# A change to a kernel

A Trainium2 kernel in raw Bass. Each change is traced through the code before it is run; then its result is given, and at the end why.

## The inputs

From the reference program:

~~~python
kernel_name = 'mk_conv_preact_d4_conv_nhwc256_r4_08f536'
~~~

The reference program's inputs, by name, type and shape:

~~~text
x: float32 [8, 16, 16, 64]
L0_conv_weight: float32 [144, 16, 16]
L0_conv_bias: float32 [16, 16]
L0_conv_gamma: float32 [16]
L0_conv_beta: float32 [16]
L0_conv_alpha: float32 [1]
L1_conv_Wq: float32 [64, 64]
L1_conv_Wk: float32 [64, 64]
L1_conv_Wv: float32 [64, 64]
L1_conv_w_lr: float32 [64]
L1_conv_w_forget: float32 [64]
L1_conv_w_eta: float32 [64]
L1_conv_w1_0: float32 [64, 128]
L1_conv_w2_0: float32 [128, 64]
L1_conv_w1_1: float32 [64, 128]
L1_conv_w2_1: float32 [128, 64]
L2_conv_W_qkv: float32 [192, 64]
L3_conv_in_w: float32 [64, 192]
L3_conv_in_b: float32 [192]
L3_conv_out_w: float32 [64, 64]
L3_conv_out_b: float32 [64]
L3_conv_gamma: float32 [64]
L3_conv_beta: float32 [64]
~~~

## The kernel

This version passes the check below. Parts that the changes do not touch are left out, as marked.

~~~python
from contextlib import ExitStack
import numpy as np
import concourse.bass as bass
from concourse import mybir
F32 = mybir.dt.float32
BF16 = mybir.dt.bfloat16
ALU = mybir.AluOpType
ACT = mybir.ActivationFunctionType
AX_X = mybir.AxisListType.X
B, H, W, C = 8, 16, 16, 64
BH, J = 2, 4
HW = H * W
POS = J * HW
NT = 2 * POS
P = 128
E1 = 128
NS = H
TOK = B * W
NK = 9
PADW = H + 6
NHD = 8
BANK = 512
GEPS = 1e-5
GC = 0.044715
GS = float(np.sqrt(2.0 / np.pi))
FILL = 1
GRAD_SCALE = 2.0 / (W * C)
MAX_LR = 0.1
CONST_COLS = {}
def _const_layout():
    at = 0
    for name, width in (("ident", P), ("pair_half", P), ("sum16", P), ("ones64", P), ("dup64", P), ("head_sel", BH * NHD),
                        ("center_d", C), ("block_j", J), ("half_sel", 2 * P), ("tok_sel", J * P), ("gate_scale", 2),
                        ("eps", 1)):
        CONST_COLS[name] = (at, at + width)
        at += width
    return at
NCONST = _const_layout()
PARAM_COLS = {}
def _param_layout():
    at = 0
    for name, width in (("conv_bias", 2), ("conv_gamma", 2), ("conv_beta", 2), ("conv_alpha", 1), ("wk", P), ("wv", P),
                        ("wq", P), ("gates", 6), ("mats_e", 3 * C), ("w1_0", E1), ("mats_d", 2 * E1), ("attn_q", P),
                        ("attn_k", P), ("attn_v", P), ("scan_w", 3 * P), ("scan_b", 3), ("out_w", P), ("out_b", 1),
                        ("ln_gamma", 1), ("ln_beta", 1)):
        PARAM_COLS[name] = (at, at + width)
        at += width
    return at
NPARAM = _param_layout()
def conv_attn_scan_kernel(nc, xs_d, band_d, const_d, param_d, out_d):
    ctx = ExitStack()
    with ctx:
        def sb(name, shape):
            return ctx.enter_context(nc.sbuf_tensor(name, shape, F32))
        sems = {}
        def sem(name):
            if name not in sems:
                sems[name] = ctx.enter_context(nc.semaphore(name))
            return sems[name]
        ps = ctx.enter_context(nc.psum_tensor("ps", [P, 8, BANK], F32))
        psf = ps[:, :, :].rearrange("p b n -> p (b n)")
        const = sb("const_sb", [P, NCONST])
        param = sb("param_sb", [P, NPARAM])
        def cst(name, rows=P):
            a, b = CONST_COLS[name]
            return const[0:rows, a:b]
        def par(name):
            a, b = PARAM_COLS[name]
            return param[:, a:b]
        ident = cst("ident")
        def carve(arena):
            at = [0]
            def take(*dims):
                n = int(np.prod(dims))
                flat = arena[:, at[0]:at[0] + n]
                at[0] += n
                if len(dims) == 1:
                    return flat
                names = "abc"[:len(dims)]
                return flat.rearrange(f"p ({' '.join(names)}) -> p {' '.join(names)}", **dict(zip(names, dims)))
            return take
        arena_conv = sb("arena_conv", [P, 1536 + 1056 + 2048])
        arena_mem = sb("arena_mem", [P, 3 * 512 * 3 + 512 * 6])
# ... lines 84 to 109 left out
        vbd = sb("vbd", [P, NS * TOK])
        ktok = sb("ktok", [P, NS * P])
        gates = sb("gates", [6, POS])
# ... lines 113 to 118 left out
        keep_now = sb("keep_now", [P, 12])
        lrn = sb("lrn", [P, NS])
        lrh = sb("lrh", [P, NS])
        we = mem_cols(3, 8 * C)
        w10 = mem_cols(J * E1)
        wd = mem_cols(3, J * E1)
# ... lines 125 to 128 left out
        act_u = sb("act_u", [P, 2, P])
# ... lines 130 to 136 left out
        z_g = sb("z_g", [P, 2, P])
        h1bd = sb("h1bd", [P, P])
        h1mv = sb("h1mv", [P, P])
        rbd = sb("rbd", [P, P])
        dhbd = sb("dhbd", [P, P])
        dz = sb("dz", [P, 2, P])
        u_tok = sb("u_tok", [P, 2, P])
        dz_tok = sb("dz_tok", [P, 2, P])
        k_fbd = mem_cols(BANK)
        h1_fbd = mem_cols(BANK)
        r_fbd = mem_cols(BANK)
        dh_fbd = mem_cols(BANK)
# ... lines 149 to 165 left out
        SW, SH = B * W, H * W
# ... lines 167 to 184 left out
        def seq_w(buf, lo, hi):
            return buf[:, :].rearrange("p (b w s) -> p b s w", b=B, w=W)[:, lo:hi, 1:H + 1, :]
        def seq_h(buf, lo, hi):
            return buf[:, :].rearrange("p (h w s) -> p s h w", h=H, w=W)[:, 1 + lo:1 + hi, :, :]
        def bhw(ap, n=B):
            return ap.rearrange("p (b h w) -> p b h w", b=n, h=H)
        def halves(buf_cols, b2):
            return buf_cols.rearrange("p (j g w) -> p j g w", j=J, g=BH)[64 * b2:64 * b2 + 64, :, b2, :]
        block = ctx.enter_context(nc.Block())
        @block.sync
        def _(sp):
            sp.dma_start(xs[:, :, :], xs_d).then_inc(sem("x_in"), 16)
            sp.dma_start(const[:, :], const_d).then_inc(sem("const_in"), 16)
            sp.dma_start(band[:, :], band_d).then_inc(sem("band_in"), 16)
            sp.dma_start(param[:, :], param_d).then_inc(sem("param_in"), 16)
            for q in range(2):
                sp.wait_ge(sem("xo_ready"), q + 1)
                sp.dma_start(out_d[:, q, :, :], xo[:, q, :, :]).then_inc(sem("out_done"), 16)
            sp.wait_ge(sem("out_done"), 32)
        @block.gpsimd
        def _(pool):
            pool.memset(inv512[:, :], 1.0 / 512.0).then_inc(sem("inv512_set"), 1)
            pool.memset(xpad[:, :, :, :], 0.0).then_inc(sem("xpad_zero"), 1)
            pool.memset(zero[:, :], 0.0).then_inc(sem("zero_set"), 1)
            pool.memset(kbd[:, :], 0.0).then_inc(sem("bd_zero"), 1)
            pool.memset(vbd[:, :], 0.0).then_inc(sem("bd_zero"), 1)
            pool.memset(h1bd[:, :], 0.0).then_inc(sem("bd_zero"), 1)
            pool.memset(rbd[:, :], 0.0).then_inc(sem("bd_zero"), 1)
            pool.memset(dhbd[:, :], 0.0).then_inc(sem("bd_zero"), 1)
            pool.memset(kpad[:, :, :, :], 0.0).then_inc(sem("kv_zero"), 1)
            pool.memset(vpad[:, :, :, :], 0.0).then_inc(sem("kv_zero"), 1)
            pool.wait_ge(sem("const_in"), 16)
            pool.wait_ge(sem("coef_ready"), 1)
            pool.wait_ge(sem("ktok_ready"), 1)
            with pool.Fori(0, NS) as t:
                pool.wait_ge(sem("g10"), t + 1)
                pool.wait_ge(sem("ktok_ready"), 1)
                pool.tensor_tensor(k_fbd[:, :].rearrange("p (j n) -> p j n", j=J),
                                   ktok[:, bass.ts(t, P)].unsqueeze(1).broadcast_to([P, J, P]),
                                   cst("block_j").unsqueeze(2).broadcast_to([P, J, P]), ALU.mult).then_inc(sem("k_fbd"), 1)
                pool.wait_ge(sem("h1_ready"), t + 1)
                pool.wait_ge(sem("v_ready"), 2)
                pool.tensor_tensor(h1mv[:, :], h1bd[:, :], vbd[:, bass.ts(t, P)], ALU.subtract).then_inc(sem("h1mv"), 1)
                pool.tensor_copy(keep_now[:, 0:8], keep_e[:, bass.ts(t, 8)]).then_inc(sem("keep_now"), 1)
                pool.tensor_copy(keep_now[:, 8:12], keep_d[:, bass.ts(t, J)]).then_inc(sem("keep_now"), 1)
                pool.wait_ge(sem("keep_now"), 2 * t + 2)
                for m, s in ((2, "w21_new"), (1, "w11_new"), (0, "w20_new")):
                    pool.wait_ge(sem(s), t + 1)
                    pool.tensor_tensor(qe[:, m, :].rearrange("p (b d) -> p b d", b=8),
                                       we[:, m, :].rearrange("p (b d) -> p b d", b=8),
                                       keep_now[:, 0:8].unsqueeze(2).broadcast_to([P, 8, C]),
                                       ALU.mult).then_inc(sem("q_e"), 1)
                pool.wait_ge(sem("w10_new"), t + 1)
                pool.tensor_tensor(q10[:, :].rearrange("p (j e) -> p j e", j=J), w10[:, :].rearrange("p (j e) -> p j e", j=J),
                                   keep_now[:, 8:12].unsqueeze(2).broadcast_to([P, J, E1]),
                                   ALU.mult).then_inc(sem("q_10"), 1)
            pool.wait_ge(sem("hf_done"), 2)
            for buf, n in ((lam_w, H), (in_w, H), (lam_h, B), (in_h, B)):
                pool.memset(buf[:, :].rearrange("p (n s) -> p n s", s=n + 1)[:, :, 0], 0.0).then_inc(sem("scan_zero"), 1)
        @block.scalar
        def _(act):
# ... lines 246 to 248 left out
            act.wait_ge(sem("gvar0"), 1)
            act.activation(gst[:, 3, :], gst[:, 2, :], ACT.Sqrt, bias=cst("eps")).then_inc(sem("gstd0"), 1)
            act.wait_ge(sem("cvar"), 1)
            act.activation(csm[:, 2, :], csm[:, 1, :], ACT.Sqrt, bias=cst("eps")).then_inc(sem("cstd"), 1)
            act.wait_ge(sem("caff"), 1)
            for m in range(2):
# ... lines 255 to 257 left out
            act.wait_ge(sem("x1_tp"), 1)
            act.activation(xc[:, :], psf[:, 2 * BANK:4 * BANK], ACT.Copy).then_inc(sem("x1_ready"), 1)
            act.wait_ge(sem("nvar"), 1)
            act.activation(nsm[:, 2, :], nsm[:, 1, :], ACT.Sqrt, bias=cst("eps")).then_inc(sem("nstd"), 1)
            for n, raw in ((0, kraw), (1, qraw)):
                act.wait_ge(sem("kq_done"), n + 1)
# ... lines 264 to 270 left out
            for b2 in range(BH):
                act.activation(vbd[:, :].rearrange("p (t j g w) -> p g t j w", t=NS, j=J, g=BH)[64 * b2:64 * b2 + 64, b2],
                               psf[64 * b2:64 * b2 + 64, 6 * BANK:8 * BANK].rearrange("p (j t w) -> p t j w", j=J, t=NS),
                               ACT.Copy).then_inc(sem("v_ready"), 1)
            act.wait_ge(sem("gate_done"), 1)
            act.activation(gates[:, :], psf[0:6, 0:POS], ACT.Sigmoid).then_inc(sem("gate_sig"), 1)
            act.preload_act_table_set("gelu_apprx_tanh_and_others")
            with act.Fori(0, NS) as t:
                def hidden(i, done, ready, kept):
                    act.wait_ge(sem(done), t + 1)
                    act.activation(act_u[:, i, :], ps[:, 4, P * i:P * i + P], ACT.Gelu_apprx_tanh).then_inc(sem(ready), 1)
                    act.activation(z_sq[:, i, :], ps[:, 4, P * i:P * i + P], ACT.Square)
                    act.activation(z_cp[:, i, :], ps[:, 4, P * i:P * i + P], ACT.Copy).then_inc(sem(kept), 1)
                def tanhs(i, y, th, t2):
                    act.wait_ge(sem(y), t + 1)
                    act.activation(z_t[:, i, :], z_y[:, i, :], ACT.Tanh, scale=GS * GC).then_inc(sem(th), 1)
                    act.wait_ge(sem(th), t + 1)
                    act.activation(z_t2[:, i, :], z_t[:, i, :], ACT.Square).then_inc(sem(t2), 1)
                def turned(m, bank, tp, cp):
                    act.wait_ge(sem(tp), t + 1)
                    act.activation(wd[:, m, :], ps[:, bank, :], ACT.Copy).then_inc(sem(cp), 1)
                def token_rows(out, col, tp, done):
                    act.wait_ge(sem(tp), t + 1)
                    act.activation(out, ps[:, 6, col:col + P], ACT.Copy).then_inc(sem(done), 1)
                hidden(0, "z0_done", "u0_ready", "z0_kept")
                token_rows(u_tok[:, 0, :], 0, "u0_tp", "u0_tok")
                tanhs(0, "y0", "tanh0", "t2_0")
                hidden(1, "z1_done", "u1_ready", "z1_kept")
                turned(0, 6, "w20_tp", "w20_d")
                token_rows(u_tok[:, 1, :], P, "u1_tp", "u1_tok")
                tanhs(1, "y1", "tanh1", "t2_1")
                token_rows(dz_tok[:, 1, :], 2 * P, "dz1_tp", "dz1_tok")
                token_rows(dz_tok[:, 0, :], 3 * P, "dz0_tp", "dz0_tok")
                turned(2, 6, "w21_tp", "w21_d")
                turned(1, 7, "w11_tp", "w11_d")
            act.wait_ge(sem("wm_tp"), 1)
            act.activation(w10m[:, :], ps[:, 4, 0:E1], ACT.Copy, scale=1.0 / B)
            act.activation(w11m[:, :], ps[:, 4, E1:2 * E1], ACT.Copy).then_inc(sem("wm_ready"), 1)
            for i in range(2):
                for n in range(4):
                    act.wait_ge(sem("zf_done"), 4 * i + n + 1)
                    act.activation(uf[:, n * BANK:(n + 1) * BANK], ps[:, n, :], ACT.Gelu_apprx_tanh).then_inc(sem("uf_ready"), 1)
            act.wait_ge(sem("nvar"), 2)
            act.activation(nsm[:, 2, :], nsm[:, 1, :], ACT.Sqrt, bias=cst("eps")).then_inc(sem("nstd"), 1)
            act.wait_ge(sem("aqkv_done"), 1)
            act.activation(aq[:, :], psf[:, 0:2 * BANK], ACT.Copy).then_inc(sem("aq_ready"), 1)
            act.wait_ge(sem("kv_zero"), 2)
            act.wait_ge(sem("aqkv_done"), 3)
            act.activation(vpad[:, :, 3:3 + H, 3:3 + W], bhw(psf[:, 4 * BANK:6 * BANK], J), ACT.Copy).then_inc(sem("av_ready"), 1)
            act.wait_ge(sem("sub_ready"), 1)
            act.activation(att[:, :, :], att[:, :, :], ACT.Exp, scale=float((C // NHD) ** -0.5)).then_inc(sem("exp_done"), 1)
            act.wait_ge(sem("att_ready"), 1)
            for n in range(NK):
                if n >= 2:
                    act.wait_ge(sem("att_tp"), n - 1)
                act.activation(attx[n % 2][:, :].rearrange("p (h d) -> p h d", d=C // NHD),
                               att[:, n, :].unsqueeze(2).broadcast_to([P, P, C // NHD]), ACT.Copy).then_inc(sem("attx_ready"), 1)
            act.wait_ge(sem("nvar"), 3)
            act.activation(nsm[:, 2, :], nsm[:, 1, :], ACT.Sqrt, bias=cst("eps")).then_inc(sem("nstd"), 1)
            act.wait_ge(sem("scan_zero"), 4)
            act.wait_ge(sem("nbias_set"), 1)
# ... lines 332 to 357 left out
        def _(dve):
            linked = [0]
            def link(ins):
                linked[0] += 1
                ins.then_inc(sem("dve_link"), 1)
                dve.wait_ge(sem("dve_link"), linked[0])
# ... lines 364 to 370 left out
            def group_cols(row):
                return gst[:, row, :].rearrange("p (b g) -> p b g", b=B).unsqueeze(3).broadcast_to([P, B, C // 2, 2])
# ... lines 373 to 388 left out
            link(dve.tensor_tensor(csm[:, 3, :], csm[:, 0, :], csm[:, 0, :], ALU.mult))
            dve.tensor_tensor(csm[:, 1, :], csm[:, 1, :], csm[:, 3, :], ALU.subtract).then_inc(sem("cvar"), 1)
            dve.wait_ge(sem("cstd"), 1)
            link(dve.reciprocal(csm[:, 2, :], csm[:, 2, :]))
# ... lines 393 to 396 left out
            dve.tensor_scalar(alpha_n[:, :], par("conv_alpha"), -1.0, None, ALU.mult)
            dve.tensor_scalar(csm[:, 6:8, :], csm[:, 4:6, :], -1.0, None, ALU.mult).then_inc(sem("caff"), 1)
            for m in range(2):
                dve.wait_ge(sem("relu"), m + 1)
# ... lines 401 to 403 left out
            def group_norm(n):
                for j in range(J):
                    dve.bn_stats(nst[:, j, :], xc[:, j * HW:(j + 1) * HW]).then_inc(sem("bn_part"), 1)
                dve.wait_ge(sem("bn_part"), J * (n + 1))
                for j in range(J):
                    last = dve.bn_aggr(nmv[:, j, :], nst[:, j, :])
                link(last)
                link(dve.tensor_tensor(nsm[:, 4, :], nmv[:, :, 0], nmv[:, :, 0], ALU.mult))
                dve.tensor_copy(nsm[:, 6, :], nmv[:, :, 0])
                dve.tensor_tensor(nsm[:, 7, :], nsm[:, 4, :], nmv[:, :, 1], ALU.add).then_inc(sem("npart"), 1)
                dve.wait_ge(sem("ngroup"), n + 1)
                link(dve.tensor_copy(nsm[:, 0:2, :], ps[:, 7, 0:2 * J].rearrange("p (s j) -> p s j", s=2)))
                link(dve.tensor_tensor(nsm[:, 3, :], nsm[:, 0, :], nsm[:, 0, :], ALU.mult))
                dve.tensor_tensor(nsm[:, 1, :], nsm[:, 1, :], nsm[:, 3, :], ALU.subtract).then_inc(sem("nvar"), 1)
                dve.wait_ge(sem("nstd"), n + 1)
                link(dve.reciprocal(nsm[:, 5, :], nsm[:, 2, :]))
                for j in range(J):
                    dve.tensor_scalar(xn[:, j * HW:(j + 1) * HW], xc[:, j * HW:(j + 1) * HW], nsm[:, 0, j:j + 1],
                                      nsm[:, 5, j:j + 1], ALU.subtract, ALU.mult).then_inc(sem("xn_ready"), 1)
            dve.wait_ge(sem("x1_ready"), 1)
            group_norm(0)
            for m, new, turned in ((0, "w20_new", None), (1, "w11_new", "w11_d"), (2, "w21_new", "w21_d")):
                dve.tensor_copy(we[:, m, :].rearrange("p (b d) -> p b d", b=8),
                                par("mats_e")[:, m * C:(m + 1) * C].unsqueeze(1).broadcast_to([P, 8, C])).then_inc(sem(new), 1)
                if turned:
                    dve.tensor_copy(wd[:, m, :].rearrange("p (j e) -> p j e", j=J),
                                    par("mats_d")[:, (m - 1) * E1:m * E1].unsqueeze(1).broadcast_to([P, J, E1]))\
                       .then_inc(sem(turned), 1)
            dve.tensor_copy(w10[:, :].rearrange("p (j e) -> p j e", j=J), par("w1_0").unsqueeze(1).broadcast_to([P, J, E1]))\
               .then_inc(sem("w10_new"), 1)
            for n in range(2):
# ... lines 435 to 458 left out
            dve.tensor_copy(lrn[:, :], ps[:, 7, 384:384 + NS])
            dve.tensor_scalar(lrh[:, :], ps[:, 7, 384:384 + NS], 0.5, None, ALU.mult).then_inc(sem("coef_ready"), 1)
            dve.wait_ge(sem("coef_ready"), 1)
            dve.wait_ge(sem("ktok_tp"), 1)
            dve.tensor_tensor(ktok[:, :].rearrange("p (t n) -> p t n", t=NS),
                              psf[:, 2 * BANK:6 * BANK].rearrange("p (t n) -> p t n", t=NS),
                              lrh[:, :].unsqueeze(2).broadcast_to([P, NS, P]), ALU.mult).then_inc(sem("ktok_ready"), 1)
            dve.wait_ge(sem("m_zero"), 3)
            dve.wait_ge(sem("g10"), 1)
            dve.wait_ge(sem("v_ready"), 2)
            with dve.Fori(0, NS) as t:
                def mom_scale(m, done):
                    if m < 3:
                        v = ps[:, m, :].rearrange("p (b d) -> p b d", b=8)
                        dve.tensor_tensor(v, v, eta_e[:, bass.ts(t, 8)].unsqueeze(2).broadcast_to([P, 8, C]), ALU.mult)\
                           .then_inc(sem(done), 1)
                    else:
                        v = ps[:, 3, :].rearrange("p (j e) -> p j e", j=J)
                        dve.tensor_tensor(v, v, eta_d[:, bass.ts(t, J)].unsqueeze(2).broadcast_to([P, J, E1]), ALU.mult)\
                           .then_inc(sem(done), 1)
                def arg(i, kept, y):
                    dve.wait_ge(sem(kept), t + 1)
                    dve.scalar_tensor_tensor(z_y[:, i, :], z_sq[:, i, :], 1.0 / GC, z_cp[:, i, :], ALU.add, ALU.mult)\
                       .then_inc(sem(y), 1)
                def slope(i, t2, s1, s2, g):
                    dve.wait_ge(sem(t2), t + 1)
                    dve.scalar_tensor_tensor(z_s1[:, i, :], z_t2[:, i, :], -1.0, z_cp[:, i, :], ALU.add, ALU.mult).then_inc(sem(s1), 1)
                    dve.wait_ge(sem(s1), t + 1)
                    dve.scalar_tensor_tensor(z_s2[:, i, :], z_sq[:, i, :], 1.0 / (3.0 * GC), z_s1[:, i, :], ALU.add, ALU.mult)\
                       .then_inc(sem(s2), 1)
                    dve.wait_ge(sem(s2), t + 1)
                    dve.scalar_tensor_tensor(z_g[:, i, :], z_s2[:, i, :], -3.0 * GC * GS, z_t[:, i, :], ALU.mult, ALU.add)\
                       .then_inc(sem(g), 1)
                def by_pair(out, col, tp, done, scale):
                    dve.wait_ge(sem(tp), t + 1)
                    dve.scalar_tensor_tensor(out[:, :].rearrange("p (j n) -> p j n", j=J),
                                             ps[:, 7, col:col + P].unsqueeze(1).broadcast_to([P, J, P]), scale,
                                             cst("block_j").unsqueeze(2).broadcast_to([P, J, P]), ALU.mult, ALU.mult)\
                       .then_inc(sem(done), 1)
                def updated(m, grad, q, q_at, done):
                    dve.wait_ge(sem(grad), t + (1 if m < 3 else 2))
                    dve.wait_ge(sem(q), q_at)
                    if m < 3:
                        dve.tensor_tensor(we[:, m, :], ps[:, m, :], qe[:, m, :], ALU.add).then_inc(sem(done), 1)
                    else:
                        dve.tensor_tensor(w10[:, :], ps[:, 3, :], q10[:, :], ALU.add).then_inc(sem(done), 1)
                mom_scale(2, "m21_scaled")
                mom_scale(1, "m11_scaled")
                dve.wait_ge(sem("h1_ps"), t + 1)
                for b2 in range(BH):
                    last = dve.tensor_tensor(halves(h1bd[:, :], b2), halves(ps[:, 5, 0:P], b2),
                                             halves(kbd[:, bass.ts(t, P)], b2), ALU.add)
                last.then_inc(sem("h1_ready"), 1)
                arg(0, "z0_kept", "y0")
                mom_scale(0, "m20_scaled")
                by_pair(h1_fbd, 0, "h1_tp", "h1_fbd", lrh[:, bass.ds(t, 1)])
                arg(1, "z1_kept", "y1")
                mom_scale(3, "m10_scaled")
                dve.wait_ge(sem("h1mv"), t + 1)
                dve.wait_ge(sem("h2_ps"), t + 1)
                for b2 in range(BH):
                    last = dve.tensor_tensor(halves(rbd[:, :], b2), halves(ps[:, 5, P:2 * P], b2), halves(h1mv[:, :], b2), ALU.add)
                last.then_inc(sem("r_ready"), 1)
                slope(1, "t2_1", "s1_1", "s2_1", "g_1")
                dve.wait_ge(sem("g_1"), t + 1)
                dve.wait_ge(sem("du1_done"), t + 1)
                dve.scalar_tensor_tensor(dz[:, 1, :], z_g[:, 1, :], 1.0, ps[:, 4, 2 * P:3 * P], ALU.add, ALU.mult).then_inc(sem("dz1_ready"), 1)
                by_pair(r_fbd, P, "r_tp", "r_fbd", lrn[:, bass.ds(t, 1)])
                dve.wait_ge(sem("r_ready"), t + 1)
                dve.wait_ge(sem("dh1_ps"), t + 1)
                for b2 in range(BH):
                    last = dve.scalar_tensor_tensor(halves(dhbd[:, :], b2), halves(ps[:, 5, 2 * P:3 * P], b2), 0.5,
                                                    halves(rbd[:, :], b2), ALU.mult, ALU.add)
                last.then_inc(sem("dh1_ready"), 1)
                slope(0, "t2_0", "s1_0", "s2_0", "g_0")
                dve.wait_ge(sem("g_0"), t + 1)
                dve.wait_ge(sem("du0_done"), t + 1)
                dve.scalar_tensor_tensor(dz[:, 0, :], z_g[:, 0, :], 1.0, ps[:, 4, 3 * P:4 * P], ALU.add, ALU.mult).then_inc(sem("dz0_ready"), 1)
                by_pair(dh_fbd, 2 * P, "dh1_tp", "dh_fbd", lrn[:, bass.ds(t, 1)])
                updated(2, "g21", "q_e", 3 * t + 1, "w21_new")
                updated(1, "g11", "q_e", 3 * t + 2, "w11_new")
                updated(3, "g10", "q_10", t + 1, "w10_new")
                updated(0, "g20", "q_e", 3 * t + 3, "w20_new")
            dve.wait_ge(sem("w10_new"), NS + 1)
            dve.wait_ge(sem("w20_new"), NS + 1)
            dve.tensor_reduce(wms[:, :, :], we[:, :, :].rearrange("p m (b d) -> p m d b", b=8), AX_X, ALU.add)
            link(dve.tensor_reduce(w10s[:, :], w10[:, :].rearrange("p (j e) -> p e j", j=J), AX_X, ALU.add))
            dve.tensor_scalar(w11s[:, :, :], wms[:, 1, :].unsqueeze(1).broadcast_to([P, 2, C]), 1.0 / B, None, ALU.mult)
            dve.tensor_scalar(wme[:, :, :], wms[:, :, :], 1.0 / B, None, ALU.mult).then_inc(sem("wm_sum"), 1)
            dve.wait_ge(sem("hf_done"), 1)
            link(dve.tensor_tensor(hf[:, :], psf[:, 4 * BANK:6 * BANK], qt[:, :], ALU.add))
# ... lines 550 to 559 left out
            def shifted(buf, n):
                dy, dx = 3 * (n // 3), 3 * (n % 3)
                return buf[:, :, dy:dy + H, dx:dx + W]
# ... lines 563 to 569 left out
            dve.tensor_tensor(att[:, :, :], s_all.rearrange("p (k n) -> p k n", k=NK),
                              mx[:, :].unsqueeze(1).broadcast_to([P, NK, P]), ALU.subtract).then_inc(sem("sub_ready"), 1)
            dve.wait_ge(sem("exp_done"), 1)
            link(dve.tensor_reduce(rs[:, :], att[:, :, :].rearrange("p k n -> p n k"), AX_X, ALU.add))
# ... lines 574 to 615 left out
        def _(pe):
# ... lines 617 to 643 left out
            def norm_group(n):
                pe.wait_ge(sem("npart"), n + 1)
                pe.matmul(ps[:, 7, 0:2 * J], cst("pair_half"), nsm[:, 6:8, :].rearrange("p s j -> p (s j)"), start=True, stop=True)\
                  .then_inc(sem("ngroup"), 1)
# ... lines 648 to 650 left out
            def project(bank, w, src):
                for n in range(2):
                    mm = pe.matmul(ps[:, bank + n, :], w, src[:, n * BANK:(n + 1) * BANK], start=True, stop=True)
                return mm
            project(0, par("wk"), xn).then_inc(sem("kq_done"), 1)
            project(2, par("wq"), xn).then_inc(sem("kq_done"), 1)
# ... lines 657 to 673 left out
            pe.wait_ge(sem("vals"), 1)
            pe.wait_ge(sem("v_ready"), 2)
            for i, gate in ((0, 2), (1, 1)):
                for b2 in range(BH):
# ... lines 678 to 692 left out
            with pe.Fori(0, NS) as t:
                def per_pair(bank, col, w, x):
                    for j in range(J):
                        mm = pe.matmul(ps[:, bank, col + 32 * j:col + 32 * j + 32], w[:, P * j:P * j + P],
                                       x[:, 32 * j:32 * j + 32], start=True, stop=True)
                    return mm
                def turn(bank, col, x):
                    return pe.transpose(ps[:, bank, col:col + P], x, ident)
                def turn_weights(bank, m):
                    for j in range(J):
                        mm = turn(bank, P * j, we[:, m, P * j:P * j + P])
                    return mm
                def keep_warm(bank):
                    for _ in range(FILL):
                        pe.matmul(ps[:, bank, :], zero_bf[:, 0:P], zero_bf[:, :], start=True, stop=True)
                keep_warm(4)
                pe.wait_ge(sem("w10_new"), t + 1)
                for j in range(J):
                    mm = pe.matmul(ps[:, 4, 32 * j:32 * j + 32], w10[:, P * j:P * j + P], kbd[:, bass.ds(t * P + 32 * j, 32)],
                                   start=True, stop=True)
                mm.then_inc(sem("z0_done"), 1)
                keep_warm(5)
                pe.wait_ge(sem("w20_new"), t + 1)
                pe.wait_ge(sem("u0_ready"), t + 1)
                per_pair(5, 0, we[:, 0, :], act_u[:, 0, :]).then_inc(sem("h1_ps"), 1)
                pe.wait_ge(sem("w21_d"), t + 1)
                turn(6, 0, act_u[:, 0, :]).then_inc(sem("u0_tp"), 1)
                pe.wait_ge(sem("z0_kept"), t + 1)
                keep_warm(4)
                pe.wait_ge(sem("w11_d"), t + 1)
                pe.wait_ge(sem("h1_ready"), t + 1)
                per_pair(4, P, wd[:, 1, :], h1bd).then_inc(sem("z1_done"), 1)
                turn(7, 0, h1bd[:, :]).then_inc(sem("h1_tp"), 1)
                pe.wait_ge(sem("u0_tok"), t + 1)
                turn_weights(6, 0).then_inc(sem("w20_tp"), 1)
                keep_warm(5)
                pe.wait_ge(sem("u1_ready"), t + 1)
                per_pair(5, P, we[:, 2, :], act_u[:, 1, :]).then_inc(sem("h2_ps"), 1)
                pe.wait_ge(sem("w20_d"), t + 1)
                turn(6, P, act_u[:, 1, :]).then_inc(sem("u1_tp"), 1)
                pe.wait_ge(sem("z1_kept"), t + 1)
                keep_warm(4)
                pe.wait_ge(sem("r_ready"), t + 1)
                per_pair(4, 2 * P, wd[:, 2, :], rbd).then_inc(sem("du1_done"), 1)
                pe.wait_ge(sem("h1_fbd"), t + 1)
                turn(7, P, rbd[:, :]).then_inc(sem("r_tp"), 1)
                keep_warm(5)
                pe.wait_ge(sem("dz1_ready"), t + 1)
                per_pair(5, 2 * P, we[:, 1, :], dz[:, 1, :]).then_inc(sem("dh1_ps"), 1)
                pe.wait_ge(sem("u1_tok"), t + 1)
                turn(6, 2 * P, dz[:, 1, :]).then_inc(sem("dz1_tp"), 1)
                pe.wait_ge(sem("m21_scaled"), t + 1)
                pe.wait_ge(sem("r_fbd"), t + 1)
                pe.matmul(ps[:, 2, :], u_tok[:, 1, :], r_fbd[:, :], start=False, stop=False, skip_group_check=True).then_inc(sem("g21"), 1)
                pe.wait_ge(sem("dh1_ready"), t + 1)
                per_pair(4, 3 * P, wd[:, 0, :], dhbd).then_inc(sem("du0_done"), 1)
                turn(7, 2 * P, dhbd[:, :]).then_inc(sem("dh1_tp"), 1)
                pe.wait_ge(sem("dz1_tok"), t + 1)
                pe.wait_ge(sem("m11_scaled"), t + 1)
                pe.matmul(ps[:, 1, :], dz_tok[:, 1, :], h1_fbd[:, :], start=False, stop=False, skip_group_check=True).then_inc(sem("g11"), 1)
                pe.wait_ge(sem("dz0_ready"), t + 1)
                turn(6, 3 * P, dz[:, 0, :]).then_inc(sem("dz0_tp"), 1)
                pe.wait_ge(sem("m10_scaled"), t + 1)
                pe.wait_ge(sem("k_fbd"), t + 1)
                pe.wait_ge(sem("dz0_tok"), t + 1)
                for j in range(J):
                    mm = pe.matmul(ps[:, 3, P * j:P * j + P], k_fbd[:, P * j:P * j + P], dz_tok[:, 0, :], start=False, stop=False,
                                   skip_group_check=True)
                mm.then_inc(sem("g10"), 1)
                pe.wait_ge(sem("m20_scaled"), t + 1)
                pe.wait_ge(sem("dh_fbd"), t + 1)
                pe.matmul(ps[:, 0, :], u_tok[:, 0, :], dh_fbd[:, :], start=False, stop=False, skip_group_check=True).then_inc(sem("g20"), 1)
                pe.wait_ge(sem("w21_new"), t + 2)
                turn_weights(6, 2).then_inc(sem("w21_tp"), 1)
                pe.wait_ge(sem("w11_new"), t + 2)
                turn_weights(7, 1).then_inc(sem("w11_tp"), 1)
            pe.wait_ge(sem("wm_sum"), 1)
            pe.matmul(ps[:, 4, 0:E1], cst("dup64"), w10s[:, :], start=True, stop=True)
            pe.transpose(ps[:, 4, E1:2 * E1], w11s[:, :, :].rearrange("p g d -> p (g d)"), ident).then_inc(sem("wm_tp"), 1)
            pe.wait_ge(sem("wm_ready"), 1)
            def up(w, src, i):
                for n in range(4):
                    bh, half = n // 2, n % 2
                    if i:
                        pe.wait_ge(sem("uf_ready"), 4 * i)
                    pe.matmul(ps[:, n, :], w[64 * bh:64 * bh + 64, :], src[64 * bh:64 * bh + 64, half * BANK:(half + 1) * BANK],
                              start=True, stop=True).then_inc(sem("zf_done"), 1)
            def down(w, bank, i):
                for n in range(4):
                    bh, half = n // 2, n % 2
                    pe.wait_ge(sem("uf_ready"), 4 * i + n + 1)
                    mm = pe.matmul(ps[64 * bh:64 * bh + 64, bank + half, :], w, uf[:, n * BANK:(n + 1) * BANK], start=True, stop=True)
                mm.then_inc(sem("hf_done"), 1)
# ... lines 786 to 791 left out
            pe.wait_ge(sem("xn_ready"), 2 * J)
            project(0, par("attn_q"), xn).then_inc(sem("aqkv_done"), 1)
            project(2, par("attn_k"), xn).then_inc(sem("aqkv_done"), 1)
            project(4, par("attn_v"), xn).then_inc(sem("aqkv_done"), 1)
            pe.wait_ge(sem("aq_ready"), 1)
            pe.wait_ge(sem("ak_ready"), 1)
# ... lines 798 to 803 left out
            def turn_att(n):
                if n >= 2:
                    pe.wait_ge(sem("pv_ready"), n - 1)
                a0 = (2 if n % 2 else 0) * BANK
                pe.wait_ge(sem("attx_ready"), n + 1)
                for i in range(8):
                    mm = pe.transpose(psf[:, a0 + i * P:a0 + (i + 1) * P], attx[n % 2][:, i * P:(i + 1) * P], ident)
                mm.then_inc(sem("att_tp"), 1)
# ... lines 812 to 851 left out
    def put(name, value):
        a, b = CONST_COLS[name]
        v = np.asarray(value, np.float32).reshape(-1, b - a)
        c[:v.shape[0], a:b] = v
# ... lines 856 to 865 left out
    half = np.zeros((6, 2, BH, 64), np.float32)
# ... lines 867 to 878 left out
def _block_diag(m):
    out = np.zeros((2 * m.shape[0], 2 * m.shape[1]), np.float32)
    out[:m.shape[0], :m.shape[1]] = m
    out[m.shape[0]:, m.shape[1]:] = m
    return out
def kernel(x, L0_conv_weight, L0_conv_bias, L0_conv_gamma, L0_conv_beta, L0_conv_alpha, L1_conv_Wq, L1_conv_Wk, L1_conv_Wv,
# ... lines 885 to 896 left out
    def put(name, value):
        a, b = PARAM_COLS[name]
        blk[:, a:b] = np.asarray(value).reshape(P, b - a)
    def rows16(v):
        return np.repeat(np.asarray(v).reshape(2, 8), 16, axis=1).T
    def twice(m):
        return np.concatenate([np.asarray(m)] * 2, axis=0)
    put("conv_bias", np.asarray(L0_conv_bias).reshape(2, P).T)
# ... lines 905 to 910 left out
    put("gates", _block_diag(np.stack([np.asarray(L1_conv_w_lr), np.asarray(L1_conv_w_forget), np.asarray(L1_conv_w_eta)], axis=1)))
    put("mats_e", np.concatenate([np.asarray(L1_conv_w2_0), np.asarray(L1_conv_w1_1).T, np.asarray(L1_conv_w2_1)], axis=1))
    put("w1_0", twice(L1_conv_w1_0))
    put("mats_d", twice(np.concatenate([np.asarray(L1_conv_w1_1), np.asarray(L1_conv_w2_1).T], axis=1)))
    wqkv = np.asarray(L2_conv_W_qkv).reshape(3, C, C)
    for n, name in enumerate(("attn_q", "attn_k", "attn_v")):
        put(name, _block_diag(wqkv[n].T))
# ... lines 918 to 928 left out
    args = [nc.dram_tensor(n, a.shape, F32, kind="ExternalInput").ap() for n, a in arrays.items()]
    out = nc.dram_tensor("out", (P, 2, J, P), F32, kind="ExternalOutput").ap()
# ... lines 931 to 935 left out
~~~

## The check

Each version is built for the chip and then run in the instruction-level simulator with its race detector on. The run must end, and the outputs must be finite and agree with the reference within bounds. A version can fail by a data race, a semaphore race, a deadlock, NaN or inf, wrong values, a read of memory that it has not written, or a refusal by the build. The simulator fills memory that was never written with NaN and refuses most reads of bytes that still belong to an earlier tile. The race detector takes semaphore waits and drains, with what follows from them, as order. Queue order serves between TensorE's matmuls and transposes, except in the row-tile case below; on another engine it does not order a compute instruction's write after an earlier compute instruction's read, whatever the distance. It also counts as data races, when nothing orders them, two engines on one PSUM bank and 32-partition quadrant, reads included; two matmuls from different row tiles of one tiling mode into one bank and quadrant; and two Pool instructions in which different Q7 cores both read or both write the same 16 partitions, the cores being counted from each operand's start partition. A wait on an engine's compute instruction covers its earlier compute instructions. Most reads of SBUF or PSUM bytes last written under another tensor's name are refused, padding included.

## Change 1, to the kernel above

~~~diff
--- before.py
+++ after.py
@@ -23,7 +23,7 @@
 GEPS = 1e-5
 GC = 0.044715
 GS = float(np.sqrt(2.0 / np.pi))
-FILL = 1
+FILL = (2, 0, 0, 2)
 GRAD_SCALE = 2.0 / (W * C)
 MAX_LR = 0.1
 CONST_COLS = {}
@@ -40,7 +40,7 @@
 def _param_layout():
     at = 0
     for name, width in (("conv_bias", 2), ("conv_gamma", 2), ("conv_beta", 2), ("conv_alpha", 1), ("wk", P), ("wv", P),
-                        ("wq", P), ("gates", 6), ("mats_e", 3 * C), ("w1_0", E1), ("mats_d", 2 * E1), ("attn_q", P),
+                        ("wq", P), ("gates", 6), ("mats_e", 3 * C), ("w1_0", E1), ("attn_q", P),
                         ("attn_k", P), ("attn_v", P), ("scan_w", 3 * P), ("scan_b", 3), ("out_w", P), ("out_b", 1),
                         ("ln_gamma", 1), ("ln_beta", 1)):
         PARAM_COLS[name] = (at, at + width)
@@ -137,6 +137,8 @@
         z_g = sb("z_g", [P, 2, P])
         h1bd = sb("h1bd", [P, P])
         h1mv = sb("h1mv", [P, P])
+        h1_tok = sb("h1_tok", [P, P])
+        spread_h1 = sb("spread_h1", [P, J])
         rbd = sb("rbd", [P, P])
         dhbd = sb("dhbd", [P, P])
         dz = sb("dz", [P, 2, P])
@@ -222,22 +224,31 @@
                 pool.tensor_tensor(k_fbd[:, :].rearrange("p (j n) -> p j n", j=J),
                                    ktok[:, bass.ts(t, P)].unsqueeze(1).broadcast_to([P, J, P]),
                                    cst("block_j").unsqueeze(2).broadcast_to([P, J, P]), ALU.mult).then_inc(sem("k_fbd"), 1)
-                pool.wait_ge(sem("h1_ready"), t + 1)
-                pool.wait_ge(sem("v_ready"), 2)
-                pool.tensor_tensor(h1mv[:, :], h1bd[:, :], vbd[:, bass.ts(t, P)], ALU.subtract).then_inc(sem("h1mv"), 1)
                 pool.tensor_copy(keep_now[:, 0:8], keep_e[:, bass.ts(t, 8)]).then_inc(sem("keep_now"), 1)
                 pool.tensor_copy(keep_now[:, 8:12], keep_d[:, bass.ts(t, J)]).then_inc(sem("keep_now"), 1)
-                pool.wait_ge(sem("keep_now"), 2 * t + 2)
-                for m, s in ((2, "w21_new"), (1, "w11_new"), (0, "w20_new")):
-                    pool.wait_ge(sem(s), t + 1)
+                pool.tensor_tensor(spread_h1[:, :], cst("block_j"), lrh[:, bass.ds(t, 1)].broadcast_to([P, J]),
+                                   ALU.mult).then_inc(sem("keep_now"), 1)
+                pool.wait_ge(sem("keep_now"), 3 * t + 3)
+                def kept_part(m, new):
+                    pool.wait_ge(sem(new), t + 1)
                     pool.tensor_tensor(qe[:, m, :].rearrange("p (b d) -> p b d", b=8),
                                        we[:, m, :].rearrange("p (b d) -> p b d", b=8),
                                        keep_now[:, 0:8].unsqueeze(2).broadcast_to([P, 8, C]),
                                        ALU.mult).then_inc(sem("q_e"), 1)
+                kept_part(2, "w21_new")
+                pool.wait_ge(sem("h1_ready"), t + 1)
+                pool.wait_ge(sem("v_ready"), 2)
+                pool.tensor_tensor(h1mv[:, :], h1bd[:, :], vbd[:, bass.ts(t, P)], ALU.subtract).then_inc(sem("h1mv"), 1)
+                kept_part(1, "w11_new")
+                kept_part(0, "w20_new")
                 pool.wait_ge(sem("w10_new"), t + 1)
                 pool.tensor_tensor(q10[:, :].rearrange("p (j e) -> p j e", j=J), w10[:, :].rearrange("p (j e) -> p j e", j=J),
                                    keep_now[:, 8:12].unsqueeze(2).broadcast_to([P, J, E1]),
                                    ALU.mult).then_inc(sem("q_10"), 1)
+                pool.wait_ge(sem("h1_tok"), t + 1)
+                pool.tensor_tensor(h1_fbd[:, :].rearrange("p (j n) -> p j n", j=J),
+                                   h1_tok[:, :].unsqueeze(1).broadcast_to([P, J, P]),
+                                   spread_h1[:, :].unsqueeze(2).broadcast_to([P, J, P]), ALU.mult).then_inc(sem("h1_fbd"), 1)
             pool.wait_ge(sem("hf_done"), 2)
             for buf, n in ((lam_w, H), (in_w, H), (lam_h, B), (in_h, B)):
                 pool.memset(buf[:, :].rearrange("p (n s) -> p n s", s=n + 1)[:, :, 0], 0.0).then_inc(sem("scan_zero"), 1)
@@ -289,20 +300,21 @@
                 def turned(m, bank, tp, cp):
                     act.wait_ge(sem(tp), t + 1)
                     act.activation(wd[:, m, :], ps[:, bank, :], ACT.Copy).then_inc(sem(cp), 1)
-                def token_rows(out, col, tp, done):
+                def token_rows(out, bank, col, tp, done):
                     act.wait_ge(sem(tp), t + 1)
-                    act.activation(out, ps[:, 6, col:col + P], ACT.Copy).then_inc(sem(done), 1)
+                    act.activation(out, ps[:, bank, col:col + P], ACT.Copy).then_inc(sem(done), 1)
                 hidden(0, "z0_done", "u0_ready", "z0_kept")
-                token_rows(u_tok[:, 0, :], 0, "u0_tp", "u0_tok")
+                turned(1, 7, "w11_tp", "w11_d")
+                token_rows(u_tok[:, 0, :], 6, 0, "u0_tp", "u0_tok")
                 tanhs(0, "y0", "tanh0", "t2_0")
                 hidden(1, "z1_done", "u1_ready", "z1_kept")
                 turned(0, 6, "w20_tp", "w20_d")
-                token_rows(u_tok[:, 1, :], P, "u1_tp", "u1_tok")
+                token_rows(h1_tok[:, :], 7, 0, "h1_tp", "h1_tok")
                 tanhs(1, "y1", "tanh1", "t2_1")
-                token_rows(dz_tok[:, 1, :], 2 * P, "dz1_tp", "dz1_tok")
-                token_rows(dz_tok[:, 0, :], 3 * P, "dz0_tp", "dz0_tok")
+                token_rows(u_tok[:, 1, :], 7, P, "u1_tp", "u1_tok")
                 turned(2, 6, "w21_tp", "w21_d")
-                turned(1, 7, "w11_tp", "w11_d")
+                token_rows(dz_tok[:, 1, :], 6, 2 * P, "dz1_tp", "dz1_tok")
+                token_rows(dz_tok[:, 0, :], 6, 3 * P, "dz0_tp", "dz0_tok")
             act.wait_ge(sem("wm_tp"), 1)
             act.activation(w10m[:, :], ps[:, 4, 0:E1], ACT.Copy, scale=1.0 / B)
             act.activation(w11m[:, :], ps[:, 4, E1:2 * E1], ACT.Copy).then_inc(sem("wm_ready"), 1)
@@ -422,13 +434,9 @@
                                       nsm[:, 5, j:j + 1], ALU.subtract, ALU.mult).then_inc(sem("xn_ready"), 1)
             dve.wait_ge(sem("x1_ready"), 1)
             group_norm(0)
-            for m, new, turned in ((0, "w20_new", None), (1, "w11_new", "w11_d"), (2, "w21_new", "w21_d")):
+            for m, new in ((0, "w20_new"), (1, "w11_new"), (2, "w21_new")):
                 dve.tensor_copy(we[:, m, :].rearrange("p (b d) -> p b d", b=8),
                                 par("mats_e")[:, m * C:(m + 1) * C].unsqueeze(1).broadcast_to([P, 8, C])).then_inc(sem(new), 1)
-                if turned:
-                    dve.tensor_copy(wd[:, m, :].rearrange("p (j e) -> p j e", j=J),
-                                    par("mats_d")[:, (m - 1) * E1:m * E1].unsqueeze(1).broadcast_to([P, J, E1]))\
-                       .then_inc(sem(turned), 1)
             dve.tensor_copy(w10[:, :].rearrange("p (j e) -> p j e", j=J), par("w1_0").unsqueeze(1).broadcast_to([P, J, E1]))\
                .then_inc(sem("w10_new"), 1)
             for n in range(2):
@@ -480,12 +488,14 @@
                     dve.wait_ge(sem(kept), t + 1)
                     dve.scalar_tensor_tensor(z_y[:, i, :], z_sq[:, i, :], 1.0 / GC, z_cp[:, i, :], ALU.add, ALU.mult)\
                        .then_inc(sem(y), 1)
-                def slope(i, t2, s1, s2, g):
+                def slope_1(i, t2, s1):
                     dve.wait_ge(sem(t2), t + 1)
                     dve.scalar_tensor_tensor(z_s1[:, i, :], z_t2[:, i, :], -1.0, z_cp[:, i, :], ALU.add, ALU.mult).then_inc(sem(s1), 1)
+                def slope_2(i, s1, s2):
                     dve.wait_ge(sem(s1), t + 1)
                     dve.scalar_tensor_tensor(z_s2[:, i, :], z_sq[:, i, :], 1.0 / (3.0 * GC), z_s1[:, i, :], ALU.add, ALU.mult)\
                        .then_inc(sem(s2), 1)
+                def slope_3(i, s2, g):
                     dve.wait_ge(sem(s2), t + 1)
                     dve.scalar_tensor_tensor(z_g[:, i, :], z_s2[:, i, :], -3.0 * GC * GS, z_t[:, i, :], ALU.mult, ALU.add)\
                        .then_inc(sem(g), 1)
@@ -511,36 +521,39 @@
                 last.then_inc(sem("h1_ready"), 1)
                 arg(0, "z0_kept", "y0")
                 mom_scale(0, "m20_scaled")
-                by_pair(h1_fbd, 0, "h1_tp", "h1_fbd", lrh[:, bass.ds(t, 1)])
+                mom_scale(3, "m10_scaled")
+                slope_1(0, "t2_0", "s1_0")
                 arg(1, "z1_kept", "y1")
-                mom_scale(3, "m10_scaled")
+                slope_2(0, "s1_0", "s2_0")
+                slope_3(0, "s2_0", "g_0")
                 dve.wait_ge(sem("h1mv"), t + 1)
                 dve.wait_ge(sem("h2_ps"), t + 1)
                 for b2 in range(BH):
                     last = dve.tensor_tensor(halves(rbd[:, :], b2), halves(ps[:, 5, P:2 * P], b2), halves(h1mv[:, :], b2), ALU.add)
                 last.then_inc(sem("r_ready"), 1)
-                slope(1, "t2_1", "s1_1", "s2_1", "g_1")
+                slope_1(1, "t2_1", "s1_1")
+                slope_2(1, "s1_1", "s2_1")
+                slope_3(1, "s2_1", "g_1")
                 dve.wait_ge(sem("g_1"), t + 1)
                 dve.wait_ge(sem("du1_done"), t + 1)
                 dve.scalar_tensor_tensor(dz[:, 1, :], z_g[:, 1, :], 1.0, ps[:, 4, 2 * P:3 * P], ALU.add, ALU.mult).then_inc(sem("dz1_ready"), 1)
-                by_pair(r_fbd, P, "r_tp", "r_fbd", lrn[:, bass.ds(t, 1)])
+                by_pair(r_fbd, 2 * P, "r_tp", "r_fbd", lrn[:, bass.ds(t, 1)])
                 dve.wait_ge(sem("r_ready"), t + 1)
                 dve.wait_ge(sem("dh1_ps"), t + 1)
                 for b2 in range(BH):
                     last = dve.scalar_tensor_tensor(halves(dhbd[:, :], b2), halves(ps[:, 5, 2 * P:3 * P], b2), 0.5,
                                                     halves(rbd[:, :], b2), ALU.mult, ALU.add)
                 last.then_inc(sem("dh1_ready"), 1)
-                slope(0, "t2_0", "s1_0", "s2_0", "g_0")
                 dve.wait_ge(sem("g_0"), t + 1)
                 dve.wait_ge(sem("du0_done"), t + 1)
                 dve.scalar_tensor_tensor(dz[:, 0, :], z_g[:, 0, :], 1.0, ps[:, 4, 3 * P:4 * P], ALU.add, ALU.mult).then_inc(sem("dz0_ready"), 1)
-                by_pair(dh_fbd, 2 * P, "dh1_tp", "dh_fbd", lrn[:, bass.ds(t, 1)])
+                by_pair(dh_fbd, 3 * P, "dh1_tp", "dh_fbd", lrn[:, bass.ds(t, 1)])
                 updated(2, "g21", "q_e", 3 * t + 1, "w21_new")
-                updated(1, "g11", "q_e", 3 * t + 2, "w11_new")
                 updated(3, "g10", "q_10", t + 1, "w10_new")
                 updated(0, "g20", "q_e", 3 * t + 3, "w20_new")
+                updated(1, "g11", "q_e", 3 * t + 2, "w11_new")
             dve.wait_ge(sem("w10_new"), NS + 1)
-            dve.wait_ge(sem("w20_new"), NS + 1)
+            dve.wait_ge(sem("w11_new"), NS + 1)
             dve.tensor_reduce(wms[:, :, :], we[:, :, :].rearrange("p m (b d) -> p m d b", b=8), AX_X, ALU.add)
             link(dve.tensor_reduce(w10s[:, :], w10[:, :].rearrange("p (j e) -> p e j", j=J), AX_X, ALU.add))
             dve.tensor_scalar(w11s[:, :, :], wms[:, 1, :].unsqueeze(1).broadcast_to([P, 2, C]), 1.0 / B, None, ALU.mult)
@@ -702,56 +715,62 @@
                     for j in range(J):
                         mm = turn(bank, P * j, we[:, m, P * j:P * j + P])
                     return mm
-                def keep_warm(bank):
-                    for _ in range(FILL):
+                def keep_warm(bank, n):
+                    for _ in range(n):
                         pe.matmul(ps[:, bank, :], zero_bf[:, 0:P], zero_bf[:, :], start=True, stop=True)
-                keep_warm(4)
+                def gradient(m, left, right, half):
+                    cols = slice(half * BANK // 2, (half + 1) * BANK // 2)
+                    return pe.matmul(ps[:, m, cols], left, right[:, cols], start=False, stop=False, skip_group_check=True)
                 pe.wait_ge(sem("w10_new"), t + 1)
                 for j in range(J):
                     mm = pe.matmul(ps[:, 4, 32 * j:32 * j + 32], w10[:, P * j:P * j + P], kbd[:, bass.ds(t * P + 32 * j, 32)],
                                    start=True, stop=True)
                 mm.then_inc(sem("z0_done"), 1)
-                keep_warm(5)
+                pe.wait_ge(sem("w11_new"), t + 1)
+                turn_weights(7, 1).then_inc(sem("w11_tp"), 1)
                 pe.wait_ge(sem("w20_new"), t + 1)
                 pe.wait_ge(sem("u0_ready"), t + 1)
                 per_pair(5, 0, we[:, 0, :], act_u[:, 0, :]).then_inc(sem("h1_ps"), 1)
-                pe.wait_ge(sem("w21_d"), t + 1)
                 turn(6, 0, act_u[:, 0, :]).then_inc(sem("u0_tp"), 1)
                 pe.wait_ge(sem("z0_kept"), t + 1)
-                keep_warm(4)
+                keep_warm(4, FILL[0])
                 pe.wait_ge(sem("w11_d"), t + 1)
                 pe.wait_ge(sem("h1_ready"), t + 1)
                 per_pair(4, P, wd[:, 1, :], h1bd).then_inc(sem("z1_done"), 1)
                 turn(7, 0, h1bd[:, :]).then_inc(sem("h1_tp"), 1)
                 pe.wait_ge(sem("u0_tok"), t + 1)
                 turn_weights(6, 0).then_inc(sem("w20_tp"), 1)
-                keep_warm(5)
+                keep_warm(5, FILL[1])
                 pe.wait_ge(sem("u1_ready"), t + 1)
                 per_pair(5, P, we[:, 2, :], act_u[:, 1, :]).then_inc(sem("h2_ps"), 1)
+                pe.wait_ge(sem("h1_tok"), t + 1)
+                turn(7, P, act_u[:, 1, :]).then_inc(sem("u1_tp"), 1)
                 pe.wait_ge(sem("w20_d"), t + 1)
-                turn(6, P, act_u[:, 1, :]).then_inc(sem("u1_tp"), 1)
+                turn_weights(6, 2).then_inc(sem("w21_tp"), 1)
                 pe.wait_ge(sem("z1_kept"), t + 1)
-                keep_warm(4)
+                keep_warm(4, FILL[2])
+                pe.wait_ge(sem("w21_d"), t + 1)
                 pe.wait_ge(sem("r_ready"), t + 1)
                 per_pair(4, 2 * P, wd[:, 2, :], rbd).then_inc(sem("du1_done"), 1)
-                pe.wait_ge(sem("h1_fbd"), t + 1)
-                turn(7, P, rbd[:, :]).then_inc(sem("r_tp"), 1)
-                keep_warm(5)
+                pe.wait_ge(sem("u1_tok"), t + 1)
+                turn(7, 2 * P, rbd[:, :]).then_inc(sem("r_tp"), 1)
+                keep_warm(5, FILL[3])
                 pe.wait_ge(sem("dz1_ready"), t + 1)
                 per_pair(5, 2 * P, we[:, 1, :], dz[:, 1, :]).then_inc(sem("dh1_ps"), 1)
-                pe.wait_ge(sem("u1_tok"), t + 1)
                 turn(6, 2 * P, dz[:, 1, :]).then_inc(sem("dz1_tp"), 1)
                 pe.wait_ge(sem("m21_scaled"), t + 1)
                 pe.wait_ge(sem("r_fbd"), t + 1)
-                pe.matmul(ps[:, 2, :], u_tok[:, 1, :], r_fbd[:, :], start=False, stop=False, skip_group_check=True).then_inc(sem("g21"), 1)
+                gradient(2, u_tok[:, 1, :], r_fbd, 0)
                 pe.wait_ge(sem("dh1_ready"), t + 1)
                 per_pair(4, 3 * P, wd[:, 0, :], dhbd).then_inc(sem("du0_done"), 1)
-                turn(7, 2 * P, dhbd[:, :]).then_inc(sem("dh1_tp"), 1)
+                turn(7, 3 * P, dhbd[:, :]).then_inc(sem("dh1_tp"), 1)
+                gradient(2, u_tok[:, 1, :], r_fbd, 1).then_inc(sem("g21"), 1)
                 pe.wait_ge(sem("dz1_tok"), t + 1)
-                pe.wait_ge(sem("m11_scaled"), t + 1)
-                pe.matmul(ps[:, 1, :], dz_tok[:, 1, :], h1_fbd[:, :], start=False, stop=False, skip_group_check=True).then_inc(sem("g11"), 1)
                 pe.wait_ge(sem("dz0_ready"), t + 1)
                 turn(6, 3 * P, dz[:, 0, :]).then_inc(sem("dz0_tp"), 1)
+                pe.wait_ge(sem("m11_scaled"), t + 1)
+                pe.wait_ge(sem("h1_fbd"), t + 1)
+                gradient(1, dz_tok[:, 1, :], h1_fbd, 0)
                 pe.wait_ge(sem("m10_scaled"), t + 1)
                 pe.wait_ge(sem("k_fbd"), t + 1)
                 pe.wait_ge(sem("dz0_tok"), t + 1)
@@ -761,11 +780,9 @@
                 mm.then_inc(sem("g10"), 1)
                 pe.wait_ge(sem("m20_scaled"), t + 1)
                 pe.wait_ge(sem("dh_fbd"), t + 1)
-                pe.matmul(ps[:, 0, :], u_tok[:, 0, :], dh_fbd[:, :], start=False, stop=False, skip_group_check=True).then_inc(sem("g20"), 1)
-                pe.wait_ge(sem("w21_new"), t + 2)
-                turn_weights(6, 2).then_inc(sem("w21_tp"), 1)
-                pe.wait_ge(sem("w11_new"), t + 2)
-                turn_weights(7, 1).then_inc(sem("w11_tp"), 1)
+                gradient(0, u_tok[:, 0, :], dh_fbd, 0)
+                gradient(0, u_tok[:, 0, :], dh_fbd, 1).then_inc(sem("g20"), 1)
+                gradient(1, dz_tok[:, 1, :], h1_fbd, 1).then_inc(sem("g11"), 1)
             pe.wait_ge(sem("wm_sum"), 1)
             pe.matmul(ps[:, 4, 0:E1], cst("dup64"), w10s[:, :], start=True, stop=True)
             pe.transpose(ps[:, 4, E1:2 * E1], w11s[:, :, :].rearrange("p g d -> p (g d)"), ident).then_inc(sem("wm_tp"), 1)
@@ -911,7 +928,6 @@
     put("gates", _block_diag(np.stack([np.asarray(L1_conv_w_lr), np.asarray(L1_conv_w_forget), np.asarray(L1_conv_w_eta)], axis=1)))
     put("mats_e", np.concatenate([np.asarray(L1_conv_w2_0), np.asarray(L1_conv_w1_1).T, np.asarray(L1_conv_w2_1)], axis=1))
     put("w1_0", twice(L1_conv_w1_0))
-    put("mats_d", twice(np.concatenate([np.asarray(L1_conv_w1_1), np.asarray(L1_conv_w2_1).T], axis=1)))
     wqkv = np.asarray(L2_conv_W_qkv).reshape(3, C, C)
     for n, name in enumerate(("attn_q", "attn_k", "attn_v")):
         put(name, _block_diag(wqkv[n].T))
~~~

### Trace

1. Hunks in order.
 - `FILL` becomes a tuple of four counts.
 - `mats_d` leaves the parameter layout, its `put` and the start-up copies into `wd`.
 - SBUF gains `h1_tok` and `spread_h1`.
 - Pool: the `h1mv` op moves, `spread_h1` is added, the `keep_now` count is 3 per trip, and Pool now builds `h1_fbd`.
 - ACT: `token_rows` takes a bank, the copies are reordered, and `h1_tok` is new.
 - DVE: `slope` is split in three, `r_fbd` and `dh_fbd` read bank 7 at 2P and 3P, and the updates run 2, 3, 0, 1. The post-loop wait becomes `w11_new`.
 - PE: the turn of `we[1]` moves to the top and that of `we[2]` to the middle, u1 goes to bank 7, and gradients 0, 1 and 2 are split in halves.

2. Parameters and space. `NPARAM` and `PARAM_COLS` come from one list, and both the use and the `put` of `mats_d` go, so later columns shift together. SBUF grows by 528 bytes per partition and loses 1024. Every `keep_warm` call passes a count. The hidden part of `kernel` is not needed here.

3. Start values of `wd`. With the DVE copies gone, who writes `wd[:, 1, :]` before trip 0 reads it? PE does `turn_weights(7, 1)`, ACT copies bank 7 and raises `w11_d` to 1, and PE waits `w11_d >= t + 1`. Turning `we[1]`, which holds w1_1 transposed in two 64-column blocks per 128, gives w1_1 twice down the rows, as `mats_d` held. `wd[2]` is the same through `w21_tp` and `w21_d`. Each of these semaphores now has one incrementer.

4. Bank 7 over a trip. The top turn fills it. ACT reads it and raises `w11_d`, and PE waits for that before `turn(7, 0, ...)`. ACT reads `h1_tok`; PE waits `h1_tok` before `turn(7, P, ...)`. ACT reads u1; PE waits `u1_tok` before `turn(7, 2 * P, ...)`. DVE reads; PE waits `r_fbd` before `turn(7, 3 * P, ...)`. DVE reads, and PE waits `dh_fbd` before gradient 0, hence before the next trip's top turn. One reader or writer at a time.

5. Bank 7 on trip 0. DVE reads `ps[:, 7, 384:...]` for `lrn` and `lrh`, and the first loop write of bank 7 no longer sits behind `h1_ready`. Is PE behind that read? PE lines 678 to 692 are left out. In the old loop PE opened with `keep_warm(4)` before any loop wait, while DVE reads `ktok` out of banks 2 to 5. The unchanged code before the loop must therefore hold PE until `ktok_ready`, which DVE issues after waiting `coef_ready`. ACT's read of banks 6 and 7 for `vbd` is held by PE's `v_ready` wait. That shuts the question, by inference from the passing order.

6. Bank 6. u0 at column 0 follows the previous trip's `dz0_tok` wait. The turn of `we[0]` follows `u0_tok`, the turn of `we[2]` follows `w20_d`, dz1 follows `w21_d`, and dz0 follows `dz1_tok`.

7. Banks 4 and 5. `keep_warm(4, 2)` follows `z0_kept`. z1 writes next, du1 is behind `z1_kept`, and du0 is behind `dz1_ready`. The next z0 is behind `dz0_ready`. In bank 5, h2 is behind `h1_ready`, `keep_warm(5, 2)` is behind `r_ready`, and the next h1 is behind `dh1_ready`. No overlap is left.

8. Banks 0 to 3. Gradient 2 half 0 adds columns 0:256; before half 1 only banks 4 and 7 are written, so the written-bits of bank 2 stay. `g21` sits on the second half. Gradient 1 straddles g10 and g20, and DVE reads bank 1 only after `g11`, the last PE instruction of the trip. Can `mom_scale(1)` of t+1 meet the read of `updated(1)` at t? There is no semaphore between them on DVE, and in the old text none either across the same back edge, where `updated(2)` and `updated(1)` precede `mom_scale(2)` and `mom_scale(1)`. Whatever the loop edge provides is unchanged, and the new pair crosses that same edge. This remains a small residue and not a finding.

9. New weights. h2 reads `we[2]` without its own wait. For t = 0, `w10_new >= 1` covers all earlier start-up copies. For t = 1, PE waits `w11_new >= 2` at the top, and `updated(1)` is DVE's last update, so it covers 2, 3 and 0. After the loop, `w11_new` at 17 covers the reductions' inputs. Each write of `we[m]` follows its gradient, issued after PE's readers, and its `q_e` count: Pool order 2, 1, 0 gives 3t+1, 3t+2, 3t+3, matching.

10. Pool scratch. `keep_now` used to be rewritten after `h1_ready`; now only `g10 >= t + 1` precedes. At t = 1 that count is 2, from PE's trip 0, where PE had waited `h1_fbd >= 1`. The `h1_fbd` op comes after all `qe` and `q10` ops, so their reads of `keep_now`, and its own read of `spread_h1`, are complete. Within the trip `keep_now >= 3t+3` covers 3, 6, ..., 48. `keep_e` and `keep_d` are written in lines not printed. Pool already waits `coef_ready` and `ktok_ready`, and the DVE start-up work presumably making them sits before these. `lrh` itself carries `coef_ready`. The operands are SBUF with matching [P, J] shapes.

11. `h1_tok` and `h1_fbd` reuse. ACT rewrites `h1_tok` at t+1 after `h1_tp`; PE had waited `h1_fbd` at t, so Pool's read is over. Pool rewrites `h1_fbd` after `h1_tok` of t+1, which follows PE's second half of gradient 1. `dz_tok[1]`, read by that last half, is rewritten only after the next `dz1_tp`.

12. Split slopes. `z_g[0]` is now made early. Its previous reader, dz0, feeds `dz0_ready`, which PE waited for before the next z0 and thus before `z0_kept`. `z_t[0]`, `z_sq[0]` and `z_cp[0]` are rewritten by ACT only after z0 of the next trip, gated by `w10_new`, later on DVE than `slope_3(0)`.

13. Deadlock walk, trip 0. PE z0, top turn; ACT u0, `w11_d`; PE h1, u0 turn; DVE `h1_ready`, y0; PE z1; ACT `t2_0` needs only y0. DVE passes `slope_1(0)`, then y1. ACT gives `w20_d` and `h1_tok`, PE turns u1 and `we[2]`, and ACT finishes `t2_1`, `u1_tok`, `w21_d`. DVE gives `r_ready`; PE du1, r turn; DVE dz1, `r_fbd`; PE dh1, dz1 turn, gradient, du0; DVE dz0, `dh_fbd`. Pool has `h1_tok` and gives `h1_fbd`. The updates follow. Trips 8 and 15 repeat with shifted counts, and no wait points forward.

14. Weighing. No certain fault appears. The riskiest new access is the top write of bank 7 on trip 0, held by the pre-loop order implied by `keep_warm(4)`; next is the early rewrite of `keep_now`, closed by `pe.wait_ge(sem("h1_fbd"), t + 1)` ahead of `g10`. The forecast is a pass, with the hidden pre-loop lines as the main doubt.

Verdict before the run: it passes the check (chance of passing: 86 in 100).

### Result

The version passed the check.

## Why change 1 passed

A near version failed with a data race:

~~~text
RaceCondition: Single-core race (core 0)
READ(arena_mem) without proper synchronization with prior op WRITE(arena_mem) which is DVE instruction #485, but this READ is only synchronized with DVE instructions through #484.
Prior Instruction I-523 : DVE TensorTensor wait:S[q_e]>=R[DVE_tmp_520] out=[dt.float32@arena_mem_set+512:[[7680, 128], [1, 512]]] in=[dt.float32@ps_set+512:[[4096, 128], [1, 512]], dt.float32@arena_mem_set+4096:[[7680, 128], [1, 512]]] op=AluOpType.add  update:S[w11_new]++1
[cut]
~~~

From that version to this one:

~~~diff
--- before.py
+++ after.py
@@ -554,5 +554,5 @@
                 updated(1, "g11", "q_e", 3 * t + 2, "w11_new")
             dve.wait_ge(sem("w10_new"), NS + 1)
-            dve.wait_ge(sem("w20_new"), NS + 1)
+            dve.wait_ge(sem("w11_new"), NS + 1)
             dve.tensor_reduce(wms[:, :, :], we[:, :, :].rearrange("p m (b d) -> p m d b", b=8), AX_X, ALU.add)
             link(dve.tensor_reduce(w10s[:, :], w10[:, :].rearrange("p (j e) -> p e j", j=J), AX_X, ALU.add))
~~~

The easiest place to break is the first read of `we` after the loop. The change moves `updated(1, "g11", ...)` behind `updated(0, "g20", ...)`, so the last DVE write of `we` in each trip now raises `w11_new`. The reductions into `wms` and `w10s` read `we` and `w10` on the same engine. `w11_new` gets 1 start-up increment and 16 in the loop, so `dve.wait_ge(sem("w11_new"), NS + 1)` waits for 17, the final write of `we[:, 1, :]`. A wait on an engine's compute instruction covers its earlier compute instructions, so it also covers updates 2, 3 and 0.

The near version still waited on `w20_new`. Its message names a write to `arena_mem` that updates `w11_new`, DVE instruction #485, and says the read is synchronized only through #484. The write is the add of `updated(1)`; the read is likely the `tensor_reduce` of all of `we`. The old order had `updated(0)` last, so there `w20_new` was enough.

The deciding rule, a semaphore wait for a read after a write on one engine, comes from the check and the message. The Trainium skill's VectorE page agrees: its DRAIN does not make a same-engine read-after-write safe.

The order of the `h1_fbd` wait before `g10` likewise keeps Pool's early rewrite of `keep_now` safe.

On a chip. No chip run of this version is shown, and a pass in the simulator leaves that open.

The trace in hindsight. The forecast was right. Step 9 decided the post-loop risk: "`w11_new` at 17 covers the reductions' inputs", recounted as 1 + 16. It did not spell out that 17 on `w20_new` would miss the last write. Step 5 rested on left-out PE lines before the loop, inferred from the old `keep_warm(4)`. Step 8 leaned on unprinted behaviour of the loop edge for `mom_scale(1)` after `updated(1)`. Step 10 presumed where `keep_e` and `keep_d` are written. The pass settles these three doubts for the simulator only.

To carry over. When same-engine updates are reordered in a loop, check that the wait after the loop names the semaphore of the update that is now last and counts its start-up increment, before anything reads all the buffers.
